# A change to a kernel

A Trainium2 kernel in raw Bass. Each change is traced through the code before it is run; then its result is given, and at the end why.

## The inputs

From the reference program:

~~~python
kernel_name = 'mk_perceiver_d1_seqx_r2_20d557'
~~~

The reference program's inputs, by name, type and shape:

~~~text
x: float32 [128, 32, 512]
ctx_1024: float32 [128, 257, 512]
mask_BxSxS2_ik0: int32 [128, 32, 257]
L0_xattn_Wq: float32 [512, 512]
L0_xattn_bq: float32 [512]
L0_xattn_Wk: float32 [512, 512]
L0_xattn_bk: float32 [512]
L0_xattn_Wv: float32 [512, 512]
L0_xattn_bv: float32 [512]
L0_xattn_Wo: float32 [512, 512]
L0_xattn_bo: float32 [512]
L0_attn_Wqkv: float32 [1536, 512]
L0_attn_Wout: float32 [512, 512]
L0_ffn_W: float32 [8, 512, 512]
L0_ffn_b: float32 [8, 512]
L0_ffn_logits: float32 [8]
L0_ffn_u: float32 [8]
~~~

## The kernel

This version passes the check below. Parts that the changes do not touch are left out, as marked.

~~~python
# ... lines 1 to 3 stand in the diff
F32 = mybir.dt.float32
F32R = mybir.dt.float32r
I32 = mybir.dt.int32
U32 = mybir.dt.uint32
ALU = mybir.AluOpType
ACT = mybir.ActivationFunctionType
AX = mybir.AxisListType
P = 128
B, S, D, H = 128, 32, 512, 16
DK = D // H
KEYS = 257
NK = KEYS - 1
C = D // P
HG = P // DK
TOK = B * S
SUP = 512
NSUP = TOK // SUP
TILES = SUP // P
PAIRS = B // 2
QUADS = B // 4
OPS = 8
SCALE = float(DK) ** -0.5
EPS = 1e-5
MASKED = -1e30
FAR = 3.0e38
def wait(eng, sem, value):
    if not (isinstance(value, int) and value <= 0):
        eng.wait_ge(sem, value)
def product3(eng, out, w_hi, w_lo, m_hi, m_lo):
    last = None
    for c in range(C):
# ... lines 35 to 70 stand in the diff
            return ctx.enter_context(nc.sbuf_tensor("a_" + name, shape, dt))
        def sem(name):
            return ctx.enter_context(nc.semaphore("a_" + name))
        raw = sb("raw", [P, 4, C, D])
        wq_hi = sb("wq_hi", [P, C, D], F32R)
        wq_lo = sb("wq_lo", [P, C, D], F32R)
        last_t = sb("last_t", [P, C, B])
        bq = sb("bq", [P, C])
# ... lines 79 to 91 stand in the diff
        PROJ, TRN, VL = (0, 1), (2, 3), 4
        weights_in = [sem(f"weights_in{k}") for k in range(4)]
        consts_in, last_in, pick_in = sem("consts_in"), sem("last_in"), sem("pick_in")
        pick_act, pick_dve = sem("pick_act"), sem("pick_dve")
        x_in = [sem("x_in0"), sem("x_in1")]
# ... lines 97 to 103 stand in the diff
        q_mm, q_evac = sem("q_mm"), sem("q_evac")
        q_stored = sem("q_stored")
        block = ctx.enter_context(nc.Block())
        hi = (wq_hi, w["wk_hi"], w["wv_hi"], w["wo_hi"])
        lo = (wq_lo, w["wk_lo"], w["wv_lo"], w["wo_lo"])
        @block.sync
        def _(sp):
            def load(s, par):
                wait(sp, transposed, 4 * (s - 1))
                sp.dma_start(x[:, par], io["x"][s].rearrange("t p n -> p t n")).then_inc(x_in[par], 16)
            def store(s):
                sp.wait_ge(q_evac, s * 4 + 4)
                sp.dma_start(scr["q"][s].rearrange("a p n -> p a n"),
                             q[:].rearrange("p a g t -> p a (g t)")).then_inc(q_stored, 16)
# ... lines 118 to 124 left out
            for k in (2, 1, 3):
                sp.dma_start(raw[:, k], io[names[k]]).then_inc(weights_in[k], 16)
            sp.dma_start(last_t[:], io["ctx_last"]).then_inc(last_in, 16)
# ... lines 128 to 142 stand in the diff
            step(0, 0)
# ... lines 144 to 148 left out
            step(NSUP - 2, 0, norm=False)
# ... lines 150 to 157 stand in the diff
                    wait(act, q_mm, (s - 1) * 4)
                act.copy(xt_hi[:, par, c, :], ps[:, TRN[c % 2], :]).then_inc(xt_hi_done, 1)
            def weight(k):
# ... lines 161 to 168 stand in the diff
                        wait(act, q_stored, s * 16)
                    act.activation(q[:, :, g, :], ps[:, PROJ[g % 2], :].rearrange("p (a t) -> p a t", t=64),
                                   ACT.Identity, bias=bqs[:, g:g + 1], scale=SCALE).then_inc(q_evac, 1)
                    if turn:
                        for c in CHUNKS_AFTER[g]:
                            high(s + 1, 1 - par, c)
                if isinstance(s, int) and s < 2:
                    weight((2, 1)[s])
            def select():
# ... lines 178 to 181 left out
                act.activation(pick[:, 1, :], pick[:, 6, :], ACT.Ln, scale=-1.0).then_inc(pick_act, 1)
                act.wait_ge(pick_dve, 2)
                act.activation(pick[:, 4, :], pick[:, 0, :], ACT.Exp, bias=pick[:, 3, 0:1],
# ... lines 185 to 203 stand in the diff
                    dve.tensor_tensor(xt_lo[:, par, c, :], ps[:, TRN[c % 2], :], xt_hi[:, par, c, :].bitcast(F32),
                                      ALU.subtract).then_inc(xt_lo_done, 1)
            def split_low(k, n):
                dve.wait_ge(hi_done, n)
                dve.tensor_tensor(lo[k][:], raw[:, k], hi[k][:].bitcast(F32), ALU.subtract).then_inc(lo_done, 1)
            def step(s, par, norm=True, turn=True):
                if norm:
                    ln(s + 2, par, s // 2 + 2 if isinstance(s, int) else nth[0])
                if turn:
                    lows(s + 1, 1 - par)
                if isinstance(s, int) and s < 2:
                    split_low((2, 1)[s], s + 2)
# ... lines 216 to 244 left out
            with dve.Fori(1, NSUP // 2 - 1) as i:
                nth[0] = i + 2
                step(i * 2, 0)
# ... lines 248 to 253 stand in the diff
                if c == 0:
                    pe.wait_ge(xn_done, s + 1)
                wait(pe, xt_lo_done, s * 4 + (c - 1))
# ... lines 257 to 260 left out
            def step(s, par, norm=True, turn=True):
                pe.wait_ge(xt_lo_done, s * 4 + 4)
                for g in range(C):
                    wait(pe, q_evac, s * 4 + (g - 1))
                    product3(pe, ps[:, PROJ[g % 2], :],
                             lambda c: wq_hi[:, c, g * P:(g + 1) * P], lambda c: wq_lo[:, c, g * P:(g + 1) * P],
                             lambda c: xt_hi[:, par, c, :], lambda c: xt_lo[:, par, c, :]).then_inc(q_mm, 1)
                    if turn:
                        for c in CHUNKS_AFTER[g]:
                            turn_chunk(s + 1, 1 - par, c)
# ... lines 271 to 284 left out
        def _(pool):
            pool.memset(w["ident"][:], 0.0).then_inc(w["ident_ready"], 1)
            pool.wait_ge(w["ident_ready"], 1)
            pool.affine_select(out=w["ident"][:], in_=w["ident"][:], compare_op=ALU.not_equal, fill=1.0,
                               base=0, pattern=[[-1, P]], channel_multiplier=1).then_inc(w["ident_ready"], 1)
def phase_b(nc, io, w, scr):
    with ExitStack() as ctx:
        def sb(name, shape, dt=F32):
# ... lines 293 to 304 stand in the diff
        qb_hi = sb("qb_hi", [P, 2, C, P], F32R)
        qb_lo = sb("qb_lo", [P, 2, C, P], F32R)
        sm = sb("sm", [P, 2, C, KEYS])
        pr = sb("pr", [P, 2, C, KEYS])
# ... lines 309 to 312 left out
        ot = sb("ot", [P, C, P])
        ot_hi = sb("ot_hi", [P, C, P], F32R)
        ot_lo = sb("ot_lo", [P, C, P], F32R)
# ... lines 316 to 332 stand in the diff
        inv_done, norm_done = sem("inv_done"), sem("norm_done")
        pt_mm, pt_evac = sem("pt_mm"), sem("pt_evac")
        pv_mm, o_done = sem("pv_mm"), sem("o_done")
        ot_hi_done, ot_done = sem("ot_hi_done"), sem("ot_done")
        op_mm, xb_done, x2_done, x2_stored = sem("op_mm"), sem("xb_done"), sem("x2_done"), sem("x2_stored")
# ... lines 338 to 341 left out
        FIRST, LAST = 1, PAIRS // 2 - 1
        @block.sync
# ... lines 344 to 366 stand in the diff
            quad_io(0)
            with sp.Fori(FIRST, LAST - 1) as i:
# ... lines 369 to 372 left out
                quad_io(i)
# ... lines 374 to 381 stand in the diff
            def expand(p, par, h, nth):
                if h == 0:
                    pool.wait_ge(q_in[par], nth * 16)
                wait(pool, sc_mm, (p * 2 + (h - 1)) * 4)
# ... lines 386 to 410 left out
        def _(act):
            def step(p, par, attend=True, project=True, ahead=True):
                def evac(n):
                    if not project:
                        return
                    act.wait_ge(proj_mm, p * 8 + (n + 1))
                    if n < 4:
                        if n == 0:
                            wait(act, sc_mm, (p - 1) * 8)
                        act.activation(kt_hi[:, par, n, :, 0:NK], ps[:, PROJ[n % 2], :].rearrange(
                            "p (h k) -> p h k", h=2), ACT.Identity, bias=w["bk"][:, n:n + 1]).then_inc(k_hi_done, 1)
                    else:
                        if n == 4:
                            wait(act, pv_mm, (p - 1) * 2)
                        act.copy(v[:, par, n - 4, :], ps[:, PROJ[n % 2], :]).then_inc(v_done, 1)
# ... lines 426 to 448 left out
                evac(4)
                evac(5)
# ... lines 451 to 456 stand in the diff
            with act.Fori(FIRST, LAST) as i:
# ... lines 458 to 462 left out
        def _(dve):
            def split(p, par, h):
# ... lines 465 to 481 stand in the diff
            def step(p, par, attend=True, project=True, ahead=True):
# ... lines 483 to 503 left out
                def norm(h):
                    if not attend:
                        return
                    b = (p - 1) * 2 + h
                    dve.wait_ge(exp_done, b * 4 + 4)
                    dve.reciprocal(rinv[:, h, :], rsum[:, h, :]).then_inc(inv_done, 1)
                    dve.wait_ge(inv_done, b + 1)
                    for g in range(C):
                        i = dve.tensor_scalar(pr[:, h, g, 0:NK], pr[:, h, g, 0:NK], rinv[:, h, g:g + 1], None,
                                              ALU.mult)
                    i.then_inc(norm_done, 1)
# ... lines 515 to 523 left out
                def quad_out():
                    k = p // 2 - 1 if isinstance(p, int) else loop[0]
                    dve.wait_ge(o_done, k * 4 + 4)
                    wait(dve, op_mm, k)
# ... lines 528 to 533 stand in the diff
                    wait(dve, x2_stored, k * 16)
                    dve.wait_ge(op_mm, k + 1)
                    dve.tensor_tensor(x2[:], ps[:, OUT, :], x[:], ALU.add).then_inc(x2_done, 1)
# ... lines 537 to 545 left out
                if ahead:
                    split(p + 1, 1 - par, 0)
                norm(1)
# ... lines 549 to 554 stand in the diff
            bk_cols = w["bk"][:].unsqueeze(2).unsqueeze(3).to_broadcast([P, C, 2, 2])
            for par in range(2):
                dve.tensor_copy(kt_hi[:, par, :, :, NK:], bk_cols).then_inc(bk_ready, 1)
            dve.wait_ge(bk_ready, 2)
            for par in range(2):
# ... lines 560 to 567 stand in the diff
            with dve.Fori(FIRST, LAST) as i:
# ... lines 569 to 574 left out
        def _(pe):
            def step(p, par, attend=True, project=True, ahead=True):
# ... lines 577 to 656 left out
                project_block(7)
# ... lines 658 to 665 stand in the diff
                loop[0] = i
# ... lines 667 to 670 left out
def phase_c(nc, io, w, scr):
    with ExitStack() as ctx:
        def sb(name, shape, dt=F32):
# ... lines 674 to 718 stand in the diff
        TURN3 = 7
        LAG = 3
        def steps(eng, step):
# ... lines 722 to 725 left out
            step(NSUP - 1, more=False)
        @block.sync
# ... lines 728 to 761 stand in the diff
                               pattern=[[1, P]], channel_multiplier=-1).then_inc(consts, 1)
            pool.wait_ge(consts, 3)
            blocks = causal[:].rearrange("p (b q) -> p b q", q=S)
            pool.affine_select(out=blocks, in_=blocks, compare_op=ALU.is_ge, fill=0.0, base=0,
                               pattern=[[-S, P // S], [0, S]], channel_multiplier=1).then_inc(consts, 1)
            pool.wait_ge(consts, 4)
# ... lines 768 to 783 stand in the diff
        def _(act):
            def high(s, c, mm, hi_sem, hi, free, count):
# ... lines 786 to 789 left out
            def step(s, prev=True, more=True):
                def evac(n):
                    act.wait_ge(qkv_mm, s * 12 + (n + 1))
                    bank = ps[:, PROJ[n % 2], :]
# ... lines 794 to 799 stand in the diff
                                               bank[r].rearrange("p (t q) -> p t q", q=P), ACT.Copy, scale=SCALE)
                    elif n < 8:
                        i = act.copy(k[:, n - 4, :], bank)
# ... lines 803 to 861 stand in the diff
                                  ALU.subtract).then_inc(lo_sem, 1)
            def ffn_add(s, t):
                if t == 0:
                    dve.wait_ge(xb_done, s + 1)
# ... lines 866 to 885 stand in the diff
                for t in range(TILES):
                    if prev:
# ... lines 888 to 923 stand in the diff
                low(NSUP - 1, c, t3_hi, t3_lo, xt3_hi, xt3_lo)
            for t in range(TILES):
                ffn_add(NSUP - 1, t)
        @block.tensor
        def _(pe):
# ... lines 929 to 937 left out
            def tile_product(s, t, x_hi, x_lo, n, mm, done, before, count):
# ... lines 939 to 943 left out
                product3(pe, ps[:, PROJ[t % 2], :], lambda c: x_hi[:, c, r], lambda c: x_lo[:, c, r],
                         lambda c: w_hi[n][:, c, :], lambda c: w_lo[n][:, c, :]).then_inc(mm, 1)
# ... lines 946 to 951 stand in the diff
                        wait(pe, x3_done, s * 4 + (n - 1))
                    out = ps[:, PROJ[n % 2], :]
# ... lines 954 to 971 left out
                def values(n):
# ... lines 973 to 979 stand in the diff
                        r = slice(j * DK, (j + 1) * DK)
# ... lines 981 to 983 left out
                    for j in range(HG):
                        r = slice(j * DK, (j + 1) * DK)
                        m = pr[:, g, j * P:(j + 1) * P]
# ... lines 987 to 1011 stand in the diff
            pe.wait_ge(t3_lo, NSUP * 4)
            for t in range(TILES):
                tile_product(NSUP - 1, t, xt3_hi, xt3_lo, 4, ffn_mm, y_done, x3_done, NSUP * 4)
def program(nc, io):
    scr_q = nc.dram_tensor("q_scratch", [PAIRS, P, C * 64], F32, kind="Internal").ap()
    scr_x2 = nc.dram_tensor("x2_scratch", [QUADS, P, D], F32, kind="Internal").ap()
    scr = {
        "q": scr_q.rearrange("(s a) p n -> s a p n", s=NSUP),
        "q_pairs": scr_q.rearrange("a p (g t) -> a p g t", g=C),
        "x2": scr_x2,
# ... lines 1022 to 1037 stand in the diff
            phase_b(nc, io, w, scr)
        phase_c(nc, io, w, scr)
def kernel(**inputs):
# ... lines 1041 to 1044 left out
    ctx = a["ctx_1024"]
# ... lines 1046 to 1065 left out
    io = dict(t)
# ... lines 1067 to 1073 left out
        io[n] = t[n].rearrange("(c p) n -> p c n", p=P)
# ... lines 1075 to 1077 left out
~~~

## The check

Each version is built for the chip and then run in the instruction-level simulator with its race detector on. The run must end, and the outputs must be finite and agree with the reference within bounds. A version can fail by a data race, a semaphore race, a deadlock, NaN or inf, wrong values, a read of memory that it has not written, or a refusal by the build. The simulator fills memory that was never written with NaN and refuses most reads of bytes that still belong to an earlier tile.

## Change 1, to the kernel above

~~~diff
--- before.py
+++ after.py
@@ -1,3 +1,4 @@
+import math
 from contextlib import ExitStack
 import concourse.bass as bass
 from concourse import mybir
@@ -35,36 +36,60 @@
         for k, (w, m) in enumerate(((w_hi, m_hi), (w_hi, m_lo), (w_lo, m_hi))):
             last = eng.matmul(out, w(c), m(c), start=(c == 0 and k == 0), stop=(c == C - 1 and k == 2))
     return last
-def normalise(dve, x, xn, stats, mv, small, gate, var_ready, seed_ready, done, step_sem, base, n):
+def normalise(dve, x, xn, w, done, step_sem, base):
+    stats, mv, small = w["stats"], w["mv"], w["small"]
+    v, y, t2 = small[:, 0, :], small[:, 1, :], small[:, 2, :]
     for t in range(TILES):
         i = dve.bn_stats(stats[:, t, :], x[:, t, :])
     i.then_inc(step_sem, 1)
     dve.wait_ge(step_sem, base + 1)
-    dve.memset(gate, 0.0)
+    dve.memset(w["gate"][:], 0.0)
     for t in range(TILES):
         i = dve.bn_aggr(mv[:, t, :], stats[:, t, :])
     i.then_inc(step_sem, 1)
     dve.wait_ge(step_sem, base + 2)
-    dve.tensor_scalar(small[:, 0, :], mv[:, :, 1], EPS, None, ALU.add).then_inc(var_ready, 1)
-    dve.wait_ge(seed_ready, n + 1)
-    dve.tensor_tensor(small[:, 2, :], small[:, 1, :], small[:, 1, :], ALU.mult).then_inc(step_sem, 1)
+    dve.tensor_scalar(v, mv[:, :, 1], EPS, None, ALU.add).then_inc(step_sem, 1)
     dve.wait_ge(step_sem, base + 3)
-    dve.tensor_tensor(small[:, 2, :], small[:, 2, :], small[:, 0, :], ALU.mult).then_inc(step_sem, 1)
-    dve.wait_ge(step_sem, base + 4)
-    dve.tensor_scalar(small[:, 2, :], small[:, 2, :], -0.5, 1.5, ALU.mult, ALU.add).then_inc(step_sem, 1)
-    dve.wait_ge(step_sem, base + 5)
-    dve.tensor_tensor(small[:, 1, :], small[:, 1, :], small[:, 2, :], ALU.mult).then_inc(step_sem, 1)
-    dve.wait_ge(step_sem, base + 6)
+    dve.tensor_scalar(y.bitcast(I32), v.bitcast(I32), -0.5, MAGIC, ALU.mult, ALU.add).then_inc(step_sem, 1)
+    for k in range(NEWTON):
+        dve.wait_ge(step_sem, base + (4 + 3 * k))
+        dve.scalar_tensor_tensor(t2, v, -0.5, y, ALU.mult, ALU.mult).then_inc(step_sem, 1)
+        dve.wait_ge(step_sem, base + (5 + 3 * k))
+        dve.tensor_tensor(t2, t2, y, ALU.mult).then_inc(step_sem, 1)
+        dve.wait_ge(step_sem, base + (6 + 3 * k))
+        dve.scalar_tensor_tensor(y, t2, 1.5, y, ALU.add, ALU.mult).then_inc(step_sem, 1)
+    dve.wait_ge(step_sem, base + LN_STEPS)
     for t in range(TILES):
         i = dve.tensor_scalar(xn[:, t, :], x[:, t, :], mv[:, t, 0:1], small[:, 1, t:t + 1],
                               ALU.subtract, ALU.mult)
     i.then_inc(done, 1)
-LN_STEPS = 6
-def rsqrt_seed(act, small, var_ready, half_sem, seed_ready, n):
-    act.wait_ge(var_ready, n + 1)
-    act.activation(small[:, 3, :], small[:, 0, :], ACT.Ln).then_inc(half_sem, 1)
-    act.wait_ge(half_sem, n + 1)
-    act.activation(small[:, 1, :], small[:, 3, :], ACT.Exp, scale=-0.5).then_inc(seed_ready, 1)
+MAGIC = 1597463007.0
+NEWTON = 3
+LN_STEPS = 4 + 3 * NEWTON
+def split_context(dve, w, p, par, h):
+    raw = w["ctx"][:, par, h]
+    keys = slice(h * NK, (h + 1) * NK)
+    for c in range(C):
+        i = dve.tensor_scalar(w["split_hi"][:, par, c, keys], raw[:, c, 0:NK], raw[:, c, NK:KEYS],
+                              None, ALU.subtract)
+    i.then_inc(w["cx_hi_done"], 1)
+    dve.wait_ge(w["cx_hi_done"], p * 2 + (h + 1))
+    for c in range(C):
+        i = dve.scalar_tensor_tensor(w["split_lo"][:, par, c, keys], raw[:, c, 0:NK], raw[:, c, NK:KEYS],
+                                     w["split_hi"][:, par, c, keys].bitcast(F32), ALU.subtract, ALU.subtract)
+    i.then_inc(w["cx_done"], 1)
+def load_context(sp, io, w, p, par):
+    for h in range(2):
+        sp.dma_start(w["ctx"][:, par, h], io["ctx"][p * 2 + h]).then_inc(w["ctx_in"][par], 16)
+def self_weight_high(act, w, n):
+    act.wait_ge(w["w_in"][n], 16)
+    act.copy(w["c_hi"][n].rearrange("p c n -> p (c n)"),
+             w["staging"][n].rearrange("p c n -> p (c n)")).then_inc(w["w_hi_done"], 1)
+def self_weight_low(dve, w, n):
+    dve.wait_ge(w["w_hi_done"], n + 1)
+    dve.tensor_tensor(w["c_lo"][n].rearrange("p c n -> p (c n)"), w["staging"][n].rearrange("p c n -> p (c n)"),
+                      w["c_hi"][n].bitcast(F32).rearrange("p c n -> p (c n)"),
+                      ALU.subtract).then_inc(w["w_lo_done"], 1)
 def phase_a(nc, io, w, scr):
     with ExitStack() as ctx:
         def sb(name, shape, dt=F32):
@@ -79,13 +104,8 @@
         bqs = sb("bqs", [P, C])
         bv = sb("bv", [P, C])
         x = sb("x", [P, 2, TILES, D])
-        xt_hi = sb("xt_hi", [P, 2, C, SUP], F32R)
-        xt_lo = sb("xt_lo", [P, 2, C, SUP], F32R)
+        xt_hi, xt_lo = w["split_hi"], w["split_lo"]
         q = sb("q", [P, SUP // 64, C, 64])
-        stats = sb("stats", [P, TILES, 6])
-        mv = sb("mv", [P, TILES, 2])
-        small = sb("small", [P, 4, TILES])
-        gate = sb("gate", [1, 1])
         pick = sb("pick", [1, 8, OPS])
         best = sb("best", [1, OPS])
         ps = ctx.enter_context(nc.psum_tensor("a_ps", [P, 8, 512], F32))
@@ -97,7 +117,6 @@
         hi_done, lo_done = sem("hi_done"), sem("lo_done")
         bqs_done = sem("bqs_done")
         vl_mm, vl_done = sem("vl_mm"), sem("vl_done")
-        var_ready, half, seed_ready = sem("var_ready"), sem("half"), sem("seed_ready")
         step_sem, xn_done = sem("ln_step"), sem("xn_done")
         transposed = sem("transposed")
         xt_hi_done, xt_lo_done = sem("xt_hi_done"), sem("xt_lo_done")
@@ -128,15 +147,20 @@
             sp.dma_start(pick[:, 0, :], io["logits"]).then_inc(pick_in, 16)
             sp.dma_start(pick[:, 1, :], io["u"]).then_inc(pick_in, 16)
             load(2, 0)
+            load(3, 1)
             store(0)
-            load(3, 1)
+            load(4, 0)
             store(1)
-            with sp.Fori(1, NSUP // 2 - 1) as i:
-                for par in range(2):
-                    load(i * 2 + (2 + par), par)
-                    store(i * 2 + par)
-            store(NSUP - 2)
-            store(NSUP - 1)
+            with sp.Fori(1, NSUP // 2 - 2) as i:
+                load(i * 2 + 3, 1)
+                store(i * 2)
+                load(i * 2 + 4, 0)
+                store(i * 2 + 1)
+            load(NSUP - 1, 1)
+            load_context(sp, io, w, 0, 0)
+            load_context(sp, io, w, 1, 1)
+            for s in range(NSUP - 4, NSUP):
+                store(s)
             sp.wait_ge(q_stored, 16 * NSUP)
         CHUNKS_AFTER = ((0, 1), (2,), (3,), ())
         def steps(eng, step, before_last):
@@ -150,8 +174,6 @@
             step(NSUP - 1, 1, norm=False, turn=False)
         @block.scalar
         def _(act):
-            def seed(s):
-                rsqrt_seed(act, small, var_ready, half, seed_ready, s)
             def high(s, par, c):
                 act.wait_ge(transposed, s * 4 + (c + 1))
                 if c == 0:
@@ -161,8 +183,6 @@
                 act.wait_ge(weights_in[k], 16)
                 act.copy(hi[k][:], raw[:, k]).then_inc(hi_done, 1)
             def step(s, par, norm=True, turn=True):
-                if norm:
-                    seed(s + 2)
                 for g in range(C):
                     act.wait_ge(q_mm, s * 4 + (g + 1))
                     if g == 0:
@@ -185,19 +205,16 @@
                                accum_out=pick[:, 5, 0:1]).then_inc(pick_act, 1)
                 act.wait_ge(pick_act, 3)
                 act.activation(pick[:, 6, 0:1], pick[:, 5, 0:1], ACT.Ln).then_inc(pick_act, 1)
-            seed(0)
             weight(0)
             for c in range(C):
                 high(0, 0, c)
-            seed(1)
             act.wait_ge(bqs_done, 1)
             steps(act, step, select)
         @block.vector
         def _(dve):
             def ln(s, par, nth):
                 dve.wait_ge(x_in[par], nth * 16)
-                normalise(dve, x[:, par], x[:, par], stats, mv, small, gate[:], var_ready, seed_ready,
-                          xn_done, step_sem, s * LN_STEPS, s)
+                normalise(dve, x[:, par], x[:, par], w, xn_done, step_sem, s * LN_STEPS)
             def lows(s, par):
                 for c in range(C):
                     dve.wait_ge(xt_hi_done, s * 4 + (c + 1))
@@ -248,6 +265,10 @@
                 step(i * 2 + 1, 1)
             select()
             step(NSUP - 2, 0, norm=False)
+            dve.wait_ge(q_mm, (NSUP - 1) * 4)
+            dve.wait_ge(w["ctx_in"][0], 32)
+            split_context(dve, w, 0, 0, 0)
+            split_context(dve, w, 0, 0, 1)
         @block.tensor
         def _(pe):
             def turn_chunk(s, par, c):
@@ -293,12 +314,10 @@
             return ctx.enter_context(nc.sbuf_tensor("b_" + name, shape, dt))
         def sem(name):
             return ctx.enter_context(nc.semaphore("b_" + name))
-        raw = sb("raw", [P, 2, 2, C, KEYS])
-        cx_hi = sb("cx_hi", [P, 2, C, 2 * NK], F32R)
-        cx_lo = sb("cx_lo", [P, 2, C, 2 * NK], F32R)
+        cx_hi, cx_lo = w["split_hi"], w["split_lo"]
         kt_hi = sb("kt_hi", [P, 2, C, 2, KEYS + 1], F32R)
         kt_lo = sb("kt_lo", [P, 2, C, 2, KEYS + 1], F32R)
-        v = sb("v", [P, 2, 4, D])
+        v = w["v"]
         mask_raw = sb("mask_raw", [P, 2, KEYS], I32)
         mask = sb("mask", [P, 2, 2, KEYS])
         qt = sb("qt", [P, 2, C, 64])
@@ -316,17 +335,16 @@
         x = sb("x", [P, D])
         x2 = sb("x2", [P, D])
         bo = sb("bo", [P, D])
-        gate = sb("gate", [1, 2 * C])
+        gate = sb("gates", [1, 2 * C])
         one = sb("one", [P, 1])
         ps = ctx.enter_context(nc.psum_tensor("b_ps", [P, 8, 512], F32))
         PROJ, SC, PT, OUT = (0, 1), (2, 3, 4), (5, 6), 7
-        ctx_in = [sem("ctx_in0"), sem("ctx_in1")]
         q_in = [sem("q_in0"), sem("q_in1")]
         mask_in, x_in, bo_in = sem("mask_in"), sem("x_in"), sem("bo_in")
         zeroed, bk_ready = sem("zeroed"), sem("bk_ready")
         qb_hi_done = sem("qb_hi_done")
         mask_ready, qb_ready = sem("mask_ready"), sem("qb_ready")
-        cx_hi_done, cx_done = sem("cx_hi_done"), sem("cx_done")
+        ctx_in, cx_done = w["ctx_in"], w["cx_done"]
         proj_mm = sem("proj_mm")
         k_hi_done, k_done, v_done = sem("k_hi_done"), sem("k_done"), sem("v_done")
         sc_mm, masked, exp_done = sem("sc_mm"), sem("masked"), sem("exp_done")
@@ -344,23 +362,24 @@
         def _(sp):
             def load_ctx(p, par):
                 wait(sp, cx_done, (p - 1) * 2)
-                for h in range(2):
-                    sp.dma_start(raw[:, par, h], io["ctx"][p * 2 + h]).then_inc(ctx_in[par], 16)
+                load_context(sp, io, w, p, par)
             def load_small(p, par):
                 wait(sp, mask_ready, p)
                 for j in range(HG):
                     sp.dma_start(mask_raw[j * S:(j + 1) * S], io["mask"][p]).then_inc(mask_in, 16)
                 wait(sp, qb_ready, (p - 1) * 8)
                 sp.dma_start(qt[:, par], scr["q_pairs"][p]).then_inc(q_in[par], 16)
-            def quad_io(k):
+            def residual_in(k):
                 wait(sp, x2_done, k)
                 sp.dma_start(x[:], io["x_tiles"][k]).then_inc(x_in, 16)
+            def result_out(k):
                 sp.wait_ge(x2_done, k + 1)
                 sp.dma_start(scr["x2"][k], x2[:]).then_inc(x2_stored, 16)
+            def quad_io(k):
+                residual_in(k)
+                result_out(k)
             sp.dma_start(bo[:], io["bo"].partition_broadcast(P)).then_inc(bo_in, 16)
-            load_ctx(0, 0)
             load_small(0, 0)
-            load_ctx(1, 1)
             for p in range(3):
                 load_ctx(p + 2, p % 2)
                 load_small(p + 1, 1 - p % 2)
@@ -374,8 +393,16 @@
             load_ctx(PAIRS - 1, 1)
             load_small(PAIRS - 2, 0)
             load_small(PAIRS - 1, 1)
+            sp.wait_ge(cx_done, (PAIRS - 1) * 2)
+            sp.wait_ge(x2_stored, 16 * TILES)
+            sp.dma_start(w["xl"], scr["x2_sup"][0]).then_inc(w["xl_in"], 16)
             quad_io(QUADS - 2)
-            quad_io(QUADS - 1)
+            residual_in(QUADS - 1)
+            sp.wait_ge(cx_done, PAIRS * 2)
+            sp.dma_start(w["staging"][0], io["wqkv"][0]).then_inc(w["w_in"][0], 16)
+            sp.wait_ge(pv_mm, (PAIRS - 1) * 2)
+            sp.dma_start(w["staging"][1], io["wqkv"][1]).then_inc(w["w_in"][1], 16)
+            result_out(QUADS - 1)
             sp.wait_ge(x2_stored, 16 * QUADS)
         @block.gpsimd
         def _(pool):
@@ -451,6 +478,10 @@
                 pt_out(1)
                 evac(6)
                 evac(7)
+                if not project:
+                    act.wait_ge(proj_mm, PAIRS * 8)
+                    self_weight_high(act, w, 0)
+                    self_weight_high(act, w, 1)
             step(0, 0, attend=False)
             step(1, 1)
             step(2, 0)
@@ -465,17 +496,7 @@
                 if h == 0:
                     wait(dve, proj_mm, (p - 1) * 8)
                     dve.wait_ge(ctx_in[par], in_count(p))
-                for c in range(C):
-                    i = dve.tensor_scalar(cx_hi[:, par, c, h * NK:(h + 1) * NK], raw[:, par, h, c, 0:NK],
-                                          raw[:, par, h, c, NK:KEYS], None, ALU.subtract)
-                i.then_inc(cx_hi_done, 1)
-                dve.wait_ge(cx_hi_done, p * 2 + (h + 1))
-                for c in range(C):
-                    i = dve.scalar_tensor_tensor(cx_lo[:, par, c, h * NK:(h + 1) * NK], raw[:, par, h, c, 0:NK],
-                                                 raw[:, par, h, c, NK:KEYS],
-                                                 cx_hi[:, par, c, h * NK:(h + 1) * NK].bitcast(F32),
-                                                 ALU.subtract, ALU.subtract)
-                i.then_inc(cx_done, 1)
+                split_context(dve, w, p, par, h)
             loop = [None]
             def in_count(p):
                 return 32 * (p // 2 + 1) if isinstance(p, int) else loop[0] * 32 + 64
@@ -528,6 +549,9 @@
                     dve.tensor_copy(ot_hi[:], ot[:]).then_inc(ot_hi_done, 1)
                     dve.wait_ge(ot_hi_done, k + 1)
                     dve.tensor_tensor(ot_lo[:], ot[:], ot_hi[:].bitcast(F32), ALU.subtract).then_inc(ot_done, 1)
+                    if not project:
+                        self_weight_low(dve, w, 0)
+                        self_weight_low(dve, w, 1)
                     dve.wait_ge(x_in, k * 16 + 16)
                     dve.tensor_tensor(x[:], x[:], bo[:], ALU.add).then_inc(xb_done, 1)
                     dve.wait_ge(xb_done, k + 1)
@@ -549,6 +573,9 @@
                 out(0)
                 if ahead:
                     split(p + 1, 1 - par, 1)
+                elif project:
+                    dve.wait_ge(w["xl_in"], 16)
+                    normalise(dve, w["xl"], w["xl"], w, w["xn2_done"], w["ln2_step"], 0)
                 out(1)
                 if attend and par == 0:
                     quad_out()
@@ -560,8 +587,6 @@
                 dve.tensor_tensor(kt_lo[:, par, :, :, NK:], bk_cols, kt_hi[:, par, :, :, NK:].bitcast(F32),
                                   ALU.subtract).then_inc(bk_ready, 1)
             dve.wait_ge(bo_in, 16)
-            split(0, 0, 0)
-            split(0, 0, 1)
             step(0, 0, attend=False)
             step(1, 1)
             step(2, 0)
@@ -658,8 +683,8 @@
                 if attend and par == 0:
                     out_projection()
             loop = [None]
+            step(0, 0, attend=False)
             pe.wait_ge(bk_ready, 4)
-            step(0, 0, attend=False)
             step(1, 1)
             step(2, 0)
             with pe.Fori(FIRST, LAST) as i:
@@ -674,45 +699,37 @@
             return ctx.enter_context(nc.sbuf_tensor("c_" + name, shape, dt))
         def sem(name):
             return ctx.enter_context(nc.semaphore("c_" + name))
-        NW = 5
-        w_hi = [sb(f"w_hi{k}", [P, C, D], F32R) for k in range(NW)]
-        w_lo = [sb(f"w_lo{k}", [P, C, D], F32R) for k in range(NW)]
-        xl = sb("xl", [P, TILES, D])
-        res = sb("res", [P, TILES, D])
+        w_hi = [w["c_hi"][0], w["c_hi"][1], sb("wv_hi", [P, C, D], F32R)[:], sb("wout_hi", [P, C, D], F32R)[:],
+                w["wo_hi"][:]]
+        w_lo = [w["c_lo"][0], w["c_lo"][1], sb("wv_lo", [P, C, D], F32R)[:], sb("wout_lo", [P, C, D], F32R)[:],
+                w["wo_lo"][:]]
+        xl, res = w["xl"], w["res"]
         xn3 = sb("xn3", [P, TILES, D])
-        xt2_hi = sb("xt2_hi", [P, C, SUP], F32R)
-        xt2_lo = sb("xt2_lo", [P, C, SUP], F32R)
-        xt3_hi = sb("xt3_hi", [P, C, SUP], F32R)
-        xt3_lo = sb("xt3_lo", [P, C, SUP], F32R)
+        (xt2_hi, xt2_lo), (xt3_hi, xt3_lo) = ((w["split_hi"][:, k], w["split_lo"][:, k]) for k in range(2))
         qb = sb("qb", [P, C, TILES, SUP])
-        k = sb("k", [P, C, SUP])
-        v = sb("v", [P, TILES, D])
+        k, v = w["v"][:, 0], w["v"][:, 1]
         pr = sb("pr", [P, 4, SUP])
-        rden = sb("rden", [P, SUP])
+        rden = sb("rden", [P, 2, SUP])
         ot = sb("ot", [P, C, P])
+        E_LOW, E_HIGH = math.exp(-10.0), math.exp(10.0)
         causal = sb("causal", [P, P])
         ones = sb("ones", [P, DK])
         bf = sb("bf", [P, D])
-        stats = sb("stats", [P, TILES, 6])
-        mv = sb("mv", [P, TILES, 2])
-        small = sb("small", [P, 4, TILES])
-        gate = sb("gate", [1, 1])
         ps = ctx.enter_context(nc.psum_tensor("c_ps", [P, 8, 512], F32))
         PROJ, TRN, SC, OT, DEN = (0, 1), (2, 3), (4, 5), (6, 2), (7, 3)
-        staging = (k, v, pr, res, xn3)
-        w_in = [sem(f"w_in{n}") for n in range(NW)]
-        w_hi_done, w_lo_done = sem("w_hi_done"), sem("w_lo_done")
-        bf_in, xl_in, res_in, stored = sem("bf_in"), sem("xl_in"), sem("res_in"), sem("stored")
+        w = dict(w, c_hi=w_hi, c_lo=w_lo, staging=w["staging"] + (v, pr[:], xn3[:]))
+        w_in, w_lo_done = w["w_in"], w["w_lo_done"]
+        bf_in, xl_in, res_in, stored = sem("bf_in"), w["xl_in"], sem("res_in"), sem("stored")
         consts = sem("consts")
         zeroed = sem("zeroed")
-        var2, half2, seed2, step2, xn2_done = (sem(n) for n in ("var2", "half2", "seed2", "step2", "xn2_done"))
-        var3, half3, seed3, step3, xn3_done = (sem(n) for n in ("var3", "half3", "seed3", "step3", "xn3_done"))
+        step2, xn2_done = w["ln2_step"], w["xn2_done"]
+        step3, xn3_done = sem("ln3_step"), sem("xn3_done")
         t2_mm, t2_hi, t2_lo = sem("t2_mm"), sem("t2_hi"), sem("t2_lo")
         t3_mm, t3_hi, t3_lo = sem("t3_mm"), sem("t3_hi"), sem("t3_lo")
         qkv_mm, qkv_evac = sem("qkv_mm"), sem("qkv_evac")
-        sc_mm, clipped, exp_done, pr_done, pv_mm = (
-            sem(n) for n in ("sc_mm", "clipped", "exp_done", "pr_done", "pv_mm"))
-        den_done, o_done, o_hi, o_lo = (sem(n) for n in ("den_done", "o_done", "o_hi", "o_lo"))
+        sc_mm, exp_done, pr_done, pv_mm, den_done = (
+            sem(n) for n in ("sc_mm", "exp_done", "pr_done", "pv_mm", "den_done"))
+        o_raw, o_done, o_hi, o_lo = (sem(n) for n in ("o_raw", "o_done", "o_hi", "o_lo"))
         out_mm, x3_done, xb_done, ffn_mm, y_done = (
             sem(n) for n in ("out_mm", "x3_done", "xb_done", "ffn_mm", "y_done"))
         block = ctx.enter_context(nc.Block())
@@ -728,34 +745,34 @@
         def _(sp):
             def load_xl(s):
                 wait(sp, t2_mm, s * 4)
-                sp.dma_start(xl[:], scr["x2_sup"][s]).then_inc(xl_in, 16)
+                sp.dma_start(xl, scr["x2_sup"][s]).then_inc(xl_in, 16)
             def load_res(s):
                 wait(sp, stored, s * 16)
-                sp.dma_start(res[:], scr["x2_sup"][s]).then_inc(res_in, 16)
+                sp.dma_start(res, scr["x2_sup"][s]).then_inc(res_in, 16)
             def store(s):
                 sp.wait_ge(y_done, s * 4 + 4)
-                sp.dma_start(io["out"][s], res[:]).then_inc(stored, 16)
+                sp.dma_start(io["out"][s], res).then_inc(stored, 16)
             def step(s, prev=True, more=True):
                 if more:
                     load_xl(s + 1)
                 if prev:
                     store(s - 1)
                 load_res(s)
-            load_xl(0)
-            for n in range(4):
-                sp.dma_start(staging[n][:], io["wqkv"][n] if n < 3 else io["wout"]).then_inc(w_in[n], 16)
+            sp.dma_start(w["staging"][2], io["wqkv"][2]).then_inc(w_in[2], 16)
+            sp.dma_start(w["staging"][3], io["wout"]).then_inc(w_in[3], 16)
             chosen = sp.alloc_register("chosen")
             sp.reg_load(chosen, w["choice"][0:1, 0:1])
             choice = sp.snap(chosen, min_val=0, max_val=OPS - 1)
             sp.dma_start(xn3[:], io["W"][choice]).then_inc(w_in[4], 16)
             sp.dma_start(bf[:], io["b"][choice].partition_broadcast(P)).then_inc(bf_in, 16)
-            sp.wait_ge(w_lo_done, 4)
             steps(sp, step)
             store(NSUP - 1)
             sp.wait_ge(stored, 16 * NSUP)
         @block.gpsimd
         def _(pool):
-            pool.memset(causal[:], 1.0).then_inc(consts, 1)
+            for g in range(C):
+                pool.memset(qb[:, g], 0.0).then_inc(zeroed, 1)
+            pool.memset(causal[:], E_HIGH).then_inc(consts, 1)
             pool.memset(ones[:], 1.0).then_inc(consts, 1)
             pool.wait_ge(consts, 2)
             pool.affine_select(out=causal[:], in_=causal[:], compare_op=ALU.is_ge, fill=0.0, base=0,
@@ -768,16 +785,22 @@
             pool.wait_ge(bf_in, 16)
             def add_bias(s):
                 pool.wait_ge(xn3_done, s + 1)
-                pool.tensor_tensor(res[:], res[:], bf[:].unsqueeze(1).to_broadcast([P, TILES, D]),
+                pool.tensor_tensor(res, res, bf[:].unsqueeze(1).to_broadcast([P, TILES, D]),
                                    ALU.add).then_inc(xb_done, 1)
             def step(s, prev=True, more=True):
                 if prev:
                     add_bias(s - 1)
-                for n in range(16):
-                    pool.wait_ge(exp_done, s * 16 + (n + 1))
-                    m = pr[:, n % 4, :].rearrange("p (j q) -> p j q", j=HG)
-                    pool.tensor_tensor(m, m, causal[:].unsqueeze(1).to_broadcast([P, HG, P]),
-                                       ALU.mult).then_inc(pr_done, 1)
+                def o_low(t):
+                    pool.wait_ge(o_hi, s * 4 + (t + 1))
+                    pool.tensor_tensor(xt3_lo[:, :, t * P:(t + 1) * P], ot[:],
+                                       xt3_hi[:, :, t * P:(t + 1) * P].bitcast(F32), ALU.subtract).then_inc(o_lo, 1)
+                for t in range(TILES):
+                    pool.wait_ge(den_done, s * 16 + (4 * t + 4))
+                    pool.wait_ge(o_raw, s * 4 + (t + 1))
+                    pool.tensor_tensor(ot[:].rearrange("p c q -> p (c q)"),
+                                       ot[:].rearrange("p c q -> p (c q)"), rden[:, t % 2],
+                                       ALU.mult).then_inc(o_done, 1)
+                    o_low(t)
             steps(pool, step)
             add_bias(NSUP - 1)
         @block.scalar
@@ -794,6 +817,8 @@
                     if n < 4:
                         if n == 0:
                             wait(act, pv_mm, s * 16)
+                        if not prev:
+                            act.wait_ge(zeroed, n + 1)
                         for j in range(HG):
                             r = slice(j * DK, (j + 1) * DK)
                             i = act.activation(qb[r, n, :, j * P:(j + 1) * P],
@@ -803,59 +828,52 @@
                     else:
                         i = act.copy(v[:, n - 8, :], bank)
                     i.then_inc(qkv_evac, 1)
+                def o_out(t):
+                    act.wait_ge(pv_mm, s * 16 + (4 * t + 4))
+                    wait(act, o_lo, s * 4 + t)
+                    act.copy(ot[:].rearrange("p c q -> p (c q)"), ps[:, OT[t % 2], :]).then_inc(o_raw, 1)
                 def o_high(t):
                     act.wait_ge(o_done, s * 4 + (t + 1))
                     if t == 0:
                         wait(act, ffn_mm, s * 4)
                     act.copy(xt3_hi[:, :, t * P:(t + 1) * P], ot[:]).then_inc(o_hi, 1)
-                evac(0)
-                if prev:
-                    rsqrt_seed(act, small, var3, half3, seed3, s - 1)
-                evac(1)
-                evac(2)
-                if more:
-                    rsqrt_seed(act, small, var2, half2, seed2, s + 1)
-                for n in range(3, 12):
+                for n in range(12):
                     evac(n)
                     if prev and 0 <= n - TURN3 < C:
                         high(s - 1, n - TURN3, t3_mm, t3_hi, xt3_hi, out_mm, s * 4)
+                    if not prev and n in (3, 7):
+                        self_weight_high(act, w, 3 + (n == 7))
                 if more:
                     for c in range(C):
                         high(s + 1, c, t2_mm, t2_hi, xt2_hi, qkv_mm, s * 12 + 12)
+                if not prev:
+                    act.wait_ge(w_lo_done, 4)
                 for n in range(16):
-                    act.wait_ge(clipped, s * 16 + (n + 1))
-                    act.activation(pr[:, n % 4, :], pr[:, n % 4, :], ACT.Exp).then_inc(exp_done, 1)
-                    if n % 4 == 2 and n > 4:
-                        o_high(n // 4 - 1)
+                    act.wait_ge(sc_mm, s * 16 + (n + 1))
+                    wait(act, pv_mm, s * 16 + (n - 3))
+                    act.activation(pr[:, n % 4, :], ps[:, SC[n % 2], :], ACT.Exp).then_inc(exp_done, 1)
+                    if n % 4 == 3 and n > 4:
+                        o_out(n // 4 - 1)
+                    if n % 4 == 1 and n > 8:
+                        o_high(n // 4 - 2)
+                o_high(2)
+                o_out(3)
                 o_high(3)
-            rsqrt_seed(act, small, var2, half2, seed2, 0)
-            for n in range(3):
-                act.wait_ge(w_in[n], 16)
-                act.copy(w_hi[n][:].rearrange("p c n -> p (c n)"),
-                         staging[n][:].rearrange("p a b -> p (a b)")).then_inc(w_hi_done, 1)
             for c in range(C):
                 high(0, c, t2_mm, t2_hi, xt2_hi, None, 0)
-            for n in range(3, NW):
-                act.wait_ge(w_in[n], 16)
-                act.copy(w_hi[n][:].rearrange("p c n -> p (c n)"),
-                         staging[n][:].rearrange("p a b -> p (a b)")).then_inc(w_hi_done, 1)
-            act.wait_ge(w_lo_done, 5)
-            act.wait_ge(zeroed, 1)
+            self_weight_high(act, w, 2)
             steps(act, step)
-            rsqrt_seed(act, small, var3, half3, seed3, NSUP - 1)
             for c in range(C):
                 high(NSUP - 1, c, t3_mm, t3_hi, xt3_hi, out_mm, NSUP * 4)
         @block.vector
         def _(dve):
             def ln2(s):
                 dve.wait_ge(xl_in, s * 16 + 16)
-                normalise(dve, xl, xl, stats, mv, small, gate[:], var2, seed2, xn2_done, step2,
-                          s * LN_STEPS, s)
+                normalise(dve, xl, xl, w, xn2_done, step2, s * LN_STEPS)
             def ln3(s):
                 dve.wait_ge(x3_done, s * 4 + 4)
                 wait(dve, t3_mm, s * 4)
-                normalise(dve, res, xn3, stats, mv, small, gate[:], var3, seed3, xn3_done, step3,
-                          s * LN_STEPS, s)
+                normalise(dve, res, xn3, w, xn3_done, step3, s * LN_STEPS)
             def low(s, c, hi_sem, lo_sem, hi, lo):
                 dve.wait_ge(hi_sem, s * 4 + (c + 1))
                 dve.tensor_tensor(lo[:, c, :], ps[:, TRN[c % 2], :], hi[:, c, :].bitcast(F32),
@@ -866,20 +884,25 @@
                 dve.wait_ge(ffn_mm, s * 4 + (t + 1))
                 dve.tensor_tensor(res[:, t, :], ps[:, PROJ[t % 2], :], res[:, t, :], ALU.add).then_inc(y_done, 1)
             def step(s, prev=True, more=True):
-                def norm(t):
-                    dve.wait_ge(pv_mm, s * 16 + (4 * t + 4))
-                    dve.reciprocal(rden[:], ps[:, DEN[t % 2], :]).then_inc(den_done, 1)
-                    dve.wait_ge(den_done, s * 4 + (t + 1))
-                    dve.tensor_tensor(ot[:].rearrange("p c q -> p (c q)"), ps[:, OT[t % 2], :], rden[:],
-                                      ALU.mult).then_inc(o_done, 1)
-                def o_low(t):
-                    dve.wait_ge(o_hi, s * 4 + (t + 1))
-                    dve.tensor_tensor(xt3_lo[:, :, t * P:(t + 1) * P], ot[:],
-                                      xt3_hi[:, :, t * P:(t + 1) * P].bitcast(F32), ALU.subtract).then_inc(o_lo, 1)
+                def divide(n):
+                    t, g = n // 4, n % 4
+                    dve.wait_ge(pv_mm, s * 16 + (n + 1))
+                    if g == 0:
+                        wait(dve, o_done, s * 4 + (t - 1))
+                    dve.reciprocal(rden[:, t % 2, g * P:(g + 1) * P],
+                                   ps[:, DEN[t % 2], g * P:(g + 1) * P]).then_inc(den_done, 1)
+                def mask(n):
+                    dve.wait_ge(exp_done, s * 16 + (n + 1))
+                    m = pr[:, n % 4, :].rearrange("p (j q) -> p j q", j=HG)
+                    dve.scalar_tensor_tensor(m, m, E_LOW, causal[:].unsqueeze(1).to_broadcast([P, HG, P]),
+                                             ALU.max, ALU.min).then_inc(pr_done, 1)
                 if prev:
                     ln3(s - 1)
                 if more:
                     ln2(s + 1)
+                if not prev:
+                    self_weight_low(dve, w, 3)
+                    self_weight_low(dve, w, 4)
                 if prev:
                     for c in range(C):
                         low(s - 1, c, t3_hi, t3_lo, xt3_hi, xt3_lo)
@@ -888,36 +911,22 @@
                         ffn_add(s - 1, t)
                     if more:
                         low(s + 1, t, t2_hi, t2_lo, xt2_hi, xt2_lo)
+                if not prev:
+                    dve.wait_ge(consts, 4)
                 for n in range(16):
-                    dve.wait_ge(sc_mm, s * 16 + (n + 1))
-                    wait(dve, pv_mm, s * 16 + (n - 3))
-                    dve.tensor_scalar(pr[:, n % 4, :], ps[:, SC[n % 2], :], 10.0, -10.0, ALU.min,
-                                      ALU.max).then_inc(clipped, 1)
-                    if n > 4 and n % 4 == 2:
-                        norm(n // 4 - 1)
-                    if n > 4 and n % 4 == 3:
-                        o_low(n // 4 - 1)
-                norm(3)
-                o_low(3)
+                    mask(n)
+                    if n > LAG:
+                        divide(n - LAG - 1)
+                for n in range(15 - LAG, 16):
+                    divide(n)
                 dve.wait_ge(res_in, s * 16 + 16)
                 for t in range(TILES):
                     dve.wait_ge(out_mm, s * 4 + (t + 1))
                     dve.tensor_tensor(res[:, t, :], ps[:, PROJ[t % 2], :], res[:, t, :],
                                       ALU.add).then_inc(x3_done, 1)
-            def split_low(n):
-                dve.wait_ge(w_hi_done, n + 1)
-                dve.tensor_tensor(w_lo[n][:].rearrange("p c n -> p (c n)"),
-                                  staging[n][:].rearrange("p a b -> p (a b)"),
-                                  w_hi[n][:].bitcast(F32).rearrange("p c n -> p (c n)"),
-                                  ALU.subtract).then_inc(w_lo_done, 1)
-            ln2(0)
-            dve.memset(qb[:], 0.0).then_inc(zeroed, 1)
-            for n in range(3):
-                split_low(n)
             for c in range(C):
                 low(0, c, t2_hi, t2_lo, xt2_hi, xt2_lo)
-            for n in range(3, NW):
-                split_low(n)
+            self_weight_low(dve, w, 2)
             steps(dve, step)
             ln3(NSUP - 1)
             for c in range(C):
@@ -946,6 +955,8 @@
             def step(s, prev=True, more=True):
                 pe.wait_ge(t2_lo, s * 4 + 4)
                 for n in range(12):
+                    if not prev and n in (0, 8):
+                        pe.wait_ge(w_lo_done, 2 + n // 8)
                     if n >= 2:
                         pe.wait_ge(qkv_evac, s * 12 + (n - 1))
                     else:
@@ -973,7 +984,8 @@
                     t, g = n // 4, n % 4
                     pe.wait_ge(pr_done, s * 16 + (n + 1))
                     if g == 0:
-                        wait(pe, o_done, s * 4 + (t - 1))
+                        wait(pe, o_raw, s * 4 + (t - 1))
+                        wait(pe, den_done, s * 16 + (4 * t - 4))
                         if t == 1 and more:
                             pe.wait_ge(t2_lo, s * 4 + 8)
                     for j in range(HG):
@@ -987,25 +999,27 @@
                         i = pe.matmul(ps[r, DEN[t % 2], g * P:(g + 1) * P], ones[:], m, start=True, stop=True)
                     i.then_inc(pv_mm, 1)
                 pe.wait_ge(qkv_evac, s * 12 + 12)
+                if not prev:
+                    pe.wait_ge(consts, 4)
                 for n in range(16):
                     t, g = n // 4, n % 4
-                    wait(pe, clipped, s * 16 + (n - 1))
+                    wait(pe, exp_done, s * 16 + (n - 1))
                     pe.matmul(ps[:, SC[n % 2], :], k[:, g, t * P:(t + 1) * P], qb[:, g, t, :],
                               start=True, stop=True).then_inc(sc_mm, 1)
                     if n >= LAG:
                         values(n - LAG)
                 for n in range(16 - LAG, 16):
                     values(n)
+                if not prev:
+                    pe.wait_ge(w_lo_done, 5)
                 for t in range(TILES):
                     pe.wait_ge(o_lo, s * 4 + (t + 1))
                     if prev:
                         tile_product(s, t, xt3_hi, xt3_lo, 3, out_mm, x3_done, y_done, s * 4)
                     else:
                         tile_product(s, t, xt3_hi, xt3_lo, 3, out_mm, x3_done, qkv_evac, s * 12 + 12)
-            pe.wait_ge(consts, 4)
             for c in range(C):
                 turn_chunk(0, c, xl, xn2_done, t2_mm, t2_lo)
-            pe.wait_ge(w_lo_done, 5)
             steps(pe, step)
             for c in range(C):
                 turn_chunk(NSUP - 1, c, xn3, xn3_done, t3_mm, t3_lo)
@@ -1022,16 +1036,29 @@
         "x2_sup": scr_x2.rearrange("(s t) p n -> s p t n", s=NSUP),
     }
     with ExitStack() as ctx:
-        w = {
-            "ident": ctx.enter_context(nc.sbuf_tensor("ident", [P, P], F32)),
-            "choice": ctx.enter_context(nc.sbuf_tensor("choice", [1, OPS], U32)),
-            "ident_ready": ctx.enter_context(nc.semaphore("ident_ready")),
-        }
+        def sb(name, shape, dt=F32):
+            return ctx.enter_context(nc.sbuf_tensor(name, shape, dt))
+        def sem(name):
+            return ctx.enter_context(nc.semaphore(name))
+        w = {"ident": sb("ident", [P, P]), "choice": sb("choice", [1, OPS], U32),
+             "split_hi": sb("split_hi", [P, 2, C, SUP], F32R), "split_lo": sb("split_lo", [P, 2, C, SUP], F32R),
+             "stats": sb("stats", [P, TILES, 6]), "mv": sb("mv", [P, TILES, 2]),
+             "small": sb("small", [P, 3, TILES]), "gate": sb("gate", [1, 1])}
+        for name in ("wk", "wv", "wo"):
+            for part in ("hi", "lo"):
+                w[f"{name}_{part}"] = sb(f"{name}_{part}", [P, C, D], F32R)
+        raw = sb("raw", [P, 2, 2 * C * KEYS])
+        w["ctx"] = raw[:].rearrange("p a (h c k) -> p a h c k", h=2, c=C)
+        w["xl"], w["res"] = (raw[:, k, 0:TILES * D].rearrange("p (t n) -> p t n", n=D) for k in range(2))
+        w["c_hi"], w["c_lo"] = ((w[f"wk_{part}"][:], w[f"wv_{part}"][:]) for part in ("hi", "lo"))
+        w["v"] = sb("v", [P, 2, 4, D])
+        w["staging"] = (w["res"], w["v"][:, 0])
+        for name in ("ident_ready", "cx_hi_done", "cx_done", "xl_in", "xn2_done", "ln2_step", "w_hi_done",
+                     "w_lo_done"):
+            w[name] = sem(name)
+        w["ctx_in"] = [sem("ctx_in0"), sem("ctx_in1")]
+        w["w_in"] = [sem(f"w_in{n}") for n in range(5)]
         with ExitStack() as cross:
-            for name in ("wk", "wv", "wo"):
-                for part in ("hi", "lo"):
-                    w[f"{name}_{part}"] = cross.enter_context(
-                        nc.sbuf_tensor(f"{name}_{part}", [P, C, D], F32R))
             w["v_last"] = cross.enter_context(nc.sbuf_tensor("v_last", [P, B, C], F32))
             w["bk"] = cross.enter_context(nc.sbuf_tensor("bk", [P, C], F32))
             phase_a(nc, io, w, scr)
~~~

### Trace

1. The diff, hunk by hunk.
- Imports: `math`.
- `normalise`: the ACT seed becomes an integer-bitcast seed plus three Newton rounds on DVE. `LN_STEPS` becomes 13. `split_context`, `load_context` and `self_weight_high/low` are new helpers.
- Phase A: `xt_hi/xt_lo` become `w["split_hi/lo"]`. The SP load/store order changes, contexts 0 and 1 are preloaded, and DVE splits pair 0.
- Phase B: `cx_*`, `v`, `ctx_in` and `cx_done` become shared. The tail loads `xl` and weights 0 and 1, and normalises `xl`.
- Phase C: buffers alias `raw`, `split_*`, `v` and the old weights. Exp reads PSUM directly, `mask` clamps on DVE, `divide` runs per `g`, ACT copies OT, and Pool multiplies and makes `xt3_lo`.
- Program: shared tensors and semaphores; `wk/wv/wo` leave `cross`.

2. Space per partition in phase C. Shared: 512+32+32768+180+49152+16448+16384 = 115476 bytes. Phase C: 32768 (four weights)+8192+32768+8192+4096+2048+512+128+2048 = 90752. The sum is 206228, below about 208 KiB. Phase A is 117540+76112 = 193652. Phase B grows by only about 180 bytes, because its large buffers merely moved. Space closes.

3. Newton counts. Increments 1 to 4 come from stats, aggr, v and seed. k=0 waits 4, 5, 6 and gives 7; k=2 waits 10, 11, 12 and gives 13 = `LN_STEPS`. Algebra: t2 = -0.5·v·y·y and y = (t2+1.5)·y, a proper inverse square root step. The integer seed passes through fp32, losing some 64 units out of 2^23 per binade, which three rounds absorb. `small` has three rows and rows 0, 1 and 2 are used.

4. Phase A SP order, NSUP=8. Does a load wait on a step whose store is still behind it? `load(4,0)` waits `transposed` 12, reached in step 1, and step 1's evacuation needs `q_stored` 16 from `store(0)`, already issued. The Fori has only i=1: `load(5)` (16), `store(2)`, `load(6)` (20), `store(3)`. `load(7)` needs 24, from step 4, which needs store 3. Every store precedes the load that needs it.

5. `split_context(dve, w, 0, 0, 0)` overwrites `split_hi[:, 0]`, read by PE in step 6. `dve.wait_ge(q_mm, (NSUP - 1) * 4)` = 28 covers step 6; step 7 uses parity 1. Closed. In phase B, `load_ctx(2, 0)` waits `cx_done` 2, already met, and `in_count(1)` = 32 matches the preload.

6. Phase B tail, PAIRS=64. `xl` is `raw[:, 0]`; `cx_done` 126 means pairs 0 to 62 are split, and pair 62 is the last of parity 0. `x2_stored` 64 covers the four tiles of `x2_sup[0]`. Does waiting before `quad_io(30)` stall DVE? Pair 62 is split a step ahead, in step 61, before step 62's quad 30. No stall. `staging[0]` (`raw[:, 1]`) follows `cx_done` 128; `staging[1]` (`v[:, 0]`) follows `pv_mm` 126, pair 62's values. ACT overwrites `wk_hi` and `wv_hi` after `proj_mm` 512. DVE's low parts follow `w_hi_done`. Both weight loads precede `result_out(31)`, so the DVE wait inside `quad_out` is fed.

7. Phase C weights. PE waits `w_lo_done` 2 at n=0, 3 at n=8 and 5 before the output product. Writing `v` at evac(8) follows the n=8 matmul, hence `self_weight_low(2)`. Writing `pr` follows `act.wait_ge(w_lo_done, 4)`. ACT makes weights 3 and 4 after evac 3 and 7, which do not depend on the DVE waits for them. `xn3` is first rewritten by `ln3(0)`, after DVE's own low(4). `zeroed` n+1 guards each `qb[:, n]`.

8. Mask arithmetic. `causal` holds exp(10) or 0; max with exp(-10), then min, gives the clipped exponential or 0. Order of exp and clip is monotone, so values agree.

9. New attention chain, first trips. ACT runs exp 0 to 7, then `o_out(0)` on `pv_mm` 4; PE issues values(3) after score 6, which needs only exp 4 complete. Pool t=0 needs `den_done` 4, from divide(3) after mask(7), and `o_raw` 1. ACT's `o_high(0)` at n=9 then gets `o_done` 1, and Pool's `o_low(0)` gives `o_lo` 1 for `o_out(1)` at n=11. Later, values(12) needs `o_raw` 2 and `den_done` 8, from n=11 and divide(7). The tail divides 12 to 15, and `o_high(2)`, `o_out(3)`, `o_high(3)` follow. No cycle.

10. Buffers of that chain. `rden[:, t % 2]` is rewritten after `o_done` s·4+t-1, so Pool has finished t-2. `ot` is rewritten after `o_lo` s·4+t. `xt3_lo` on Pool inherits the `ffn_mm` guard through `o_hi`. Pool touches only SBUF here, as the Trainium skill's PSUM page requires.

11. PSUM banks. OT=(6,2), DEN=(7,3). PE's guard before tile t is at g==0 only: `wait(pe, den_done, s * 16 + (4 * t - 4))`, which covers t-2 and says nothing of the current t. Is DVE's read now inside the period in which PE fills the bank? Removed `norm(t)` waited for `pv_mm` 4t+4, the full bank. New `divide(n)` waits only `dve.wait_ge(pv_mm, s * 16 + (n + 1))` and reads `ps[:, DEN[t % 2], g * P:(g + 1) * P]`. At s=0, divide(0) follows mask(4) and needs `pv_mm` 1. Mask(4) follows exp(4), which follows score(4). PE then issues values(1), score(5), values(2), score(6), values(3).

12. Values(1) writes `ps[r, DEN[t % 2], g * P:(g + 1) * P]` with t=0, g=1: bank 7, columns 128 to 255, in all four 32-row groups. Divide(0) reads bank 7, columns 0 to 127, on all partitions. Does any wait separate them? Values(1) waits `pr_done` 2 and, since g≠0, nothing on `den_done`. Divide(0) waits `pv_mm` 1, already met while values(1) is pending. The bytes are disjoint, but the Trainium skill's PSUM page says two engines on one bank and quadrant collide even at disjoint columns, and asks for guards by bank and quadrant. The same holds for divide(1) against values(2), and in bank 3 for odd t.

13. Could the DVE lag serialise it by accident? The lag `if n > LAG` places divide(0) after mask(4), the period of values(1) to values(3). Only g=3 reads see a finished bank. OT is unaffected, since `o_out` waits for all four groups.

14. Weighing. Waits, counts, space and aliasing hold where printed. The remaining fault is the unordered PE write and DVE read in one DEN bank, met in the first supertile of phase C on an ordinary schedule. The doubt is whether the check reports a bank conflict with disjoint columns; the byte ranges themselves are ordered. The forecast is a PSUM bank conflict, with a pass as the alternative.

Verdict before the run: it fails with a data race (chance of passing: 38 in 100).

### Result

The version failed with a data race.

~~~text
PsumBankConflict: PSUM bank conflict (core 0): DVE READ(c_ps) and the earlier PE WRITE(c_ps) both use PSUM bank 7, partitions 0-31, and nothing orders them: the earlier instruction is PE instruction #13915 and engine DVE is only synchronized with PE instructions through #13901.
Prior Instruction I-6118 :  PE Matmult out=[dt.float32@c_ps_set+3840:[[4096, 32], [1, 128]]] in=[dt.float32@c_pr_set+1024:[[2048, 128], [1, 128]], dt.float32@c_ones_set:[[32, 128], [1, 32]]] start_tensor_calc=True stop_tensor_calc=True tile_size=(128, 32) tile_position=(0, 0) 
Current Instruction I-5139 : DVE Reciprocal wait:S[c_pv_mm]>=1 out=[dt.float32@c_rden_set:[[1024, 128], [1, 128]]] in=[dt.float32@c_ps_set+3584:[[4096, 128], [1, 128]]]  update:S[c_den_done]++1
~~~

## Trying a fix

Steps 11 and 12 found this fault: the message's DVE Reciprocal, waiting for `c_pv_mm` 1, reads bank 7 while PE's Matmult at byte 3840 writes columns 128 to 255. A repair can make every `divide` wait for its tile's fourth `pv_mm` increment, which covers both DEN banks.

~~~diff
--- before.py
+++ after.py
@@ -887,5 +887,5 @@
                 def divide(n):
                     t, g = n // 4, n % 4
-                    dve.wait_ge(pv_mm, s * 16 + (n + 1))
+                    dve.wait_ge(pv_mm, s * 16 + (4 * t + 4))
                     if g == 0:
                         wait(dve, o_done, s * 4 + (t - 1))
~~~

The DEN bank is full before any read, and `den_done` holds PE off until tile t's reads end. The new risk is a deadlock: `divide(4t)` follows `mask(4t+4)` and needs `values(4t+3)`, which follows `score(4t+6)` and needs only `exp(4t+4)` and `mask(4t+3)`. Both precede it, and the last divides follow `mask(15)`. No count or space changes. A later fault in phase C or a wrong value could still be hidden. Chance of passing: 86 in 100.

The patched version passed the check.

The run confirms that the full-tile wait ends the conflict without deadlock; the patched version was not run on a chip. It cures the fault, giving up the overlap of dividing one quarter while PE fills the others. The forecast's "every `divide`" asks too much: with this repair only the wait at g 0 is needed, since the tile's later divides stand behind it in DVE's queue. In the cause, 3840 is no "byte": the element offset gives columns 256 to 383, g 2. In the forecast, "needs only" leaves out `wait(pe, o_raw, s * 4 + (t - 1))` and the other g 0 waits ahead of `values(4t+3)`.

## Why change 1 failed

The rule is that of the Trainium skill's PSUM page: guard PSUM by bank and quadrant, since a TensorE write and a VectorE read collide even at disjoint columns. Before the change, `norm(t)` waited for `pv_mm` 4t+4, so the bank was full before DVE read it. A run on a chip could go wrong too, if the two accesses overlap in time.

The trace in hindsight. Steps 11 and 12 decided it: a wait for n+1 where the removed code waited for the full tile, and the bank-and-quadrant rule.

Step 12 took `values(1)` as the partner of `divide(0)`; the message names a write of `values(2)`. Both follow score 4 and both are unordered with that read, so the cause is the same.

The first result settles step 14's doubt: the check does report a conflict between disjoint columns of one bank. That run stopped at the race, so it left step 9's "No cycle" open. The patched version kept the order of `o_out` and `o_high`, made the DVE waits stricter, and ran to the end.

Step 6 rests partly on left-out lines, the PE code that increments `proj_mm` and `pv_mm` in phase B.

To carry over. When a read of a PSUM bank is split into finer pieces, check that each piece's read is ordered, before or after, with every access that another engine makes to that bank and quadrant, rather than only with those to the columns read.
